# A change to a kernel

A Trainium2 kernel in raw Bass. Each change is traced through the code before it is run; then its result is given, and at the end why.

## The inputs

The reference program's inputs, by name, type and shape:

~~~text
x: float32 [4, 2048, 512]
ctx_1024: float32 [4, 77, 512]
L0_xattn_Wq: float32 [512, 512]
L0_xattn_Wo: float32 [512, 512]
L0_ffn_clip_x: float32 [1]
L0_ffn_clip_down: float32 [1]
L0_ffn_w_gate: float32 [1408, 512]
L0_ffn_w_up: float32 [1408, 512]
L0_ffn_w_down: float32 [512, 1408]
~~~

## The kernel

This version passes the check below. Parts that the changes do not touch are left out, as marked.

~~~python
from contextlib import ExitStack
import math
import numpy as np
import concourse.bass as bass
from concourse import mybir
P = 128
F32 = mybir.dt.float32
F32R = mybir.dt.float32r
BF16 = mybir.dt.bfloat16
F16 = mybir.dt.float16
I8 = mybir.dt.int8
ACT = mybir.ActivationFunctionType
ALU = mybir.AluOpType
AX = mybir.AxisListType
RMAX = bass.bass_isa.ReduceOp.max
BATCH, SEQ, D = 4, 2048, 512
KEYS = 77
HEADS = 16
DH = D // HEADS
INNER = 1408
EPS = 1e-5
QMAX = 127.0
KT = D // P
HG = P // DH
GROUPS = D // P
TOK = 512
TT = TOK // P
BLOCKS = BATCH * SEQ // TOK
BPB = SEQ // TOK
# ... lines 30 to 33 left out
STEPS = 4 * BLOCKS
# ... lines 35 to 44 left out
def after(eng, sem, n, cap=STEPS):
    if isinstance(n, int):
        if n <= 0:
            return
        n = min(n, cap)
    eng.wait_ge(sem, n)
class Chain:
    def __init__(self, eng, sem):
        self.eng, self.sem, self.n, self.base = eng, sem, 0, 0
    def step(self, ins):
        ins.then_inc(self.sem, 1)
        self.n += 1
        self.eng.wait_ge(self.sem, self.base + self.n)
    def enter_loop(self, u, per_turn):
        self.before, self.per = self.base + self.n, per_turn
# ... lines 60 to 63 left out
def xattn_ffn(nc, x, xT_all, ctxT, WqT, WoT, clip_x, clip_down, w_gate, w_up, w_down, ident, headmask, negsel, out):
# ... lines 65 to 74 left out
    with ExitStack() as top:
        keep = lambda n, s, dt=F32: top.enter_context(nc.sbuf_tensor(n, s, dt))
        sem = lambda n: top.enter_context(nc.semaphore(n))
# ... lines 78 to 86 left out
        x1_out = [sem(f"x1_out{g}") for g in range(TT)]
        x1_in = [sem(f"e_x1_in{p}") for p in range(2)]
        gu_in = [sem(f"e_gu_in{n}") for n in range(len(GU_CHUNKS))]
        dn_in = sem("e_dn_in")
        ds_in = sem("ds_in")
# ... lines 92 to 118 left out
            expand(nc, x1_d, h_d, gu, c8, sg, x1, h, hmax, mom, spread, sig, wscale, id32, id16, x1_out, x1_in, gu_in)
            contract(nc, h_d, x1_d, out_t, gu, dn, hc8, y, h, x1, hmax, sig, dscale, id32, dn_in, ds_in)
class Item:
    def __init__(self, n):
        self.n, self.block, self.g = n, n // GROUPS, n % GROUPS
        self.par, self.batch, self.ring = self.block % 2, self.block // BPB, n % RINGQ
# ... lines 125 to 131 stand in the diff
    def __init__(self, i):
        self.i, self.raw = i, i % 2
        self.down = i >= 2 * IT
        self.row, c = divmod(i - 2 * IT, 2 * DCH) if self.down else (i, 0)
        self.measured = not self.down or c < DCH
        self.coded = not self.down or c >= DCH
# ... lines 138 to 141 left out
        self.scale = i if not self.down else 2 * IT + self.row
# ... lines 143 to 150 left out
def attend(nc, x_t, x_k, ctxT, WqT, WoT, clip_x, clip_down, w_gate, w_up, w_down, ident, headmask, negsel,
           x1_d, gu_d, dn_d, dsc_d, rs_d, id32, id16, wscale, dscale, sig, mom, spread, xT, wq, xs, xt32,
           gu, x1, dn, x1_out, x1_in, gu_in, dn_in, ds_in):
    PER = GROUPS * BPB
    NK = BATCH * KEYS
    xlnv, xr0, xrt, xrs, xlo, xhi, clip = spread
    m4 = mom[:].rearrange("p b t m -> p (b t) m")
    FRONT = slice(0, TILES - TT)
    mean, var, top, low = (m4[:, FRONT, k] for k in range(4))
    with ExitStack() as st:
        sb = lambda n, s, dt=F32: st.enter_context(nc.sbuf_tensor(n, s, dt))
        ps = lambda n, s, dt=F32: st.enter_context(nc.psum_tensor(n, s, dt))
        sem = lambda n: st.enter_context(nc.semaphore(n))
        wo = sb("a_wo", [P, 2, KT, D], F32R)
        xr = sb("a_xr", [P, TT, D])
        with ExitStack() as pro:
            wc32 = pro.enter_context(nc.sbuf_tensor("p_wc32", [P, KT, D], F32))
        qT = sb("a_qT", [P, RINGQ, 2, TOK], F32R)
        with ExitStack() as pro:
# ... lines 170 to 178 stand in the diff
        kbd = sb("a_kbd", [P, 2, GROUPS, HG, KEYS], F32R)
# ... lines 180 to 188 stand in the diff
        att = sb("a_att", [P, TOK])
        q32 = sb("a_q32", [P, 2, TOK])
        rsb = sb("a_rsb", [P, 2, TOK])
        mx = sb("a_mx", [P, TT, P])
        mT = sb("a_mT", [P, TOK], F32R)
        neg = sb("a_neg", [P, GROUPS])
        negw = sb("a_negw", [P, GROUPS, KEYS], F32R)
        ones = sb("a_ones", [KEYS, DH], F16)
        hmask = sb("a_hmask", [P, HG])
# ... lines 198 to 212 left out
        mv = sb("a_mv", [P, 2, TT, 2])
# ... lines 214 to 216 left out
        r0 = sb("a_r0", [P, TT])
        rt = sb("a_rt", [P, TT])
        rv = sb("a_rv", [P, TT])
        rs = sb("a_rs", [P, SQ])
        rsT = sb("a_rsT", [P, SQ])
        S = ps("a_S", [P, 4, 512])
        Q = ps("a_Q", [P, 512])
        O = ps("a_O", [P, 512])
        A = ps("a_A", [P, 512])
        DN = ps("a_DN", [P, 512])
        xs_in = [sem(f"a_xs_in{r}") for r in range(RINGS)]
        xt_in = [sem(f"a_xt_in{r}") for r in range(RINGX)]
        xr_in = [sem(f"a_xr_in{g}") for g in range(TT)]
        wq_in = [sem(f"a_wq_in{n}") for n in range(2)]
        rsb_in = [sem(f"a_rsb_in{n}") for n in range(2)]
        w_raw_in = [sem(f"w_raw_in{r}") for r in range(2)]
        w_turned = [sem(f"w_turned{r}") for r in range(2)]
        w_out = [sem(f"w_out{r}") for r in range(2)]
        ds_out, ds_turned = sem("w_ds_out"), sem("w_ds_turned")
# ... lines 236 to 243 stand in the diff
         summed, valued, ln_done, rcp_rdy, att_rdy, aT_h, aT_l, projected, x1_rdy, mom_rdy, wsum, centred,
         wc_hi, wc_lo, own_d, own_a) = (sem("a_" + n) for n in (
             "w_in", "c_in", "wo_hi", "wo_lo", "consts", "mx_zero", "statted", "r0_rdy", "rs_rdy", "rs_out", "r_turned", "rsb_rdy",
             "xT_h", "xT_l", "q_done", "q_scaled", "qT_h", "qT_l", "scored", "m_scored", "maxed", "m_turned", "mT_rdy", "exped",
             "summed", "valued", "ln_done", "rcp_rdy", "att_rdy", "aT_h", "aT_l", "projected", "x1_rdy", "mom_rdy", "wsum", "centred",
# ... lines 249 to 251 left out
        SLOTS = range(FIRST, STEPS + 9)
        def at(k, lag):
            return Item(k + lag) if 0 <= k + lag < STEPS else None
        def measured_at(k):
            return [Item(k + lag) for lag, lo, hi in STAT_LAGS if lo <= k + lag < hi]
        turn_of = {n.n: i for i, n in enumerate(n for k in SLOTS for n in measured_at(k))}
# ... lines 258 to 261 left out
        def row_stored_at(k):
            n = at(k, 6) if k == 2 else at(k, 7)
            return n if n and n.g == 0 and n.block > 1 and (n.block == 2) == (k == 2) else None
        def q_bank(n):
            return O if n in (1, 3, 5) else Q
        Q_FREE = (0, 0, 1, 2, 3, 4, 5)
        def projection(n):
            return O[:] if n.block < BLOCKS - 1 else S[:, n.g]
# ... lines 270 to 279 stand in the diff
                wqs = WqT.rearrange("(k p) d -> p k d", p=P)
                sp.dma_start(wq32[:, 0:2], wqs[:, 0:2]).then_inc(wq_in[0], 16)
                sp.dma_start(cx32[:], ctxT.rearrange("(k p) n -> p k n", p=P)).then_inc(cx_in, 16)
                sp.dma_start(wq32[:, 2:4], wqs[:, 2:4]).then_inc(wq_in[1], 16)
                for n in range(TT):
# ... lines 285 to 315 left out
                for k in SLOTS:
# ... lines 317 to 347 left out
                    if (n := row_stored_at(k)):
                        sp.wait_ge(rs_rdy, n.block + 1)
                        for q in range(0, P, SQ):
                            sp.dma_start(rs_d[n.block, :, q:q + SQ], rsT[q:q + TT]).then_inc(rs_out, 16)
                    if (n := row_stored_at(k - 1)):
                        sp.wait_ge(rs_out, 16 * (P // SQ) * (n.block - 1))
                        sp.wait_ge(q_scaled, n.n - TT)
                        sp.dma_start(rsb[:, n.par], rs_d[n.block:n.block + 1].rearrange("b t p -> b (t p)").to_broadcast([P, TOK])
                                     ).then_inc(rsb_in[n.par], 16)
                    c = k - (STEPS - 4)
                    if 0 <= c < len(GU_CHUNKS):
                        sp.wait_ge(q_done, STEPS)
# ... lines 360 to 363 left out
                    if 3 <= c < 5:
                        sp.wait_ge(statted, STEPS)
# ... lines 366 to 368 left out
                    if c == 5:
                        sp.wait_ge(xT_l, STEPS)
                        sp.wait_ge(statted, STEPS)
                        sp.dma_start(dn[:].rearrange("p r k n -> p r (k n)"), dn_d.rearrange("r p n -> p r n")).then_inc(dn_in, 16)
            @block.gpsimd
            def _(pool):
                own = Chain(pool, own_p)
                nc.gpsimd.memset(allones[:], 1.0).then_inc(consts, 1)
                nc.gpsimd.memset(epsb[:], EPS).then_inc(consts, 1)
                nc.gpsimd.memset(ebias[:], EXP_BITS * math.log(2.0)).then_inc(consts, 1)
                def spread_k(b, j):
                    nc.gpsimd.tensor_scalar(kbd[:, b % 2, :, j], kt[:, b, 0].bitcast(F32), hmask[:, j:j + 1], None,
                                            ALU.mult).then_inc(kbd_rdy, 1)
                for k in SLOTS:
                    for n in [n for n in (at(k, 8), at(k, 7)) if n and (n.block == 0) == (n.n == k + 8)]:
# ... lines 384 to 405 stand in the diff
                            nc.gpsimd.tensor_tensor(kt[:, :, 1, g], k32[:, g].rearrange("p (b k) -> p b k", b=BATCH),
                                                    kt[:, :, 0, g].bitcast(F32), ALU.subtract).then_inc(k_lo, 1)
                    if k == -5:
                        nc.gpsimd.memset(mx[:], 0.0).then_inc(mx_zero, 1)
                        nc.gpsimd.memset(ones[:], 1.0).then_inc(consts, 1)
                        pool.wait_ge(c_in, 16)
                        nc.gpsimd.tensor_copy(negw[:], neg[:].unsqueeze(2).to_broadcast([P, GROUPS, KEYS])).then_inc(consts, 1)
                        pool.wait_ge(mask_in, 16)
                        pool.wait_ge(k_hi, GROUPS)
                        for j in range(HG):
                            spread_k(0, j)
                    if 0 <= k < KT:
                        pool.wait_ge(wo_hi, k + 1)
                        nc.gpsimd.tensor_tensor(wo[:, 1, k], wo32[:, k], wo[:, 0, k].bitcast(F32), ALU.subtract).then_inc(wo_lo, 1)
                    b, j = k // PER + 1, k % PER - 4
                    if 0 <= j < HG and 1 <= b < BATCH:
                        after(pool, m_scored, PER * (b - 1))
                        spread_k(b, j)
                    if k == 8:
                        nc.gpsimd.tensor_copy(id16[:], id32[:])
                    if (w := weight(k - W_FIRST - 2)) and w.coded:
# ... lines 427 to 436 stand in the diff
                def root(b):
                    act.wait_ge(statted, block_measured(b))
                    nc.scalar.activation(lnv[:], mv[:, b % 2, :, 1], ACT.Ln, bias=epsb[:, 0:1]).then_inc(own_a, 1)
                    act.wait_ge(own_a, b + 1)
                    nc.scalar.activation(r0[:], lnv[:], ACT.Exp, scale=-0.5).then_inc(r0_rdy, 1)
# ... lines 442 to 452 stand in the diff
                for k in SLOTS:
                    done = at(k, -3)
# ... lines 455 to 467 stand in the diff
                    if done:
                        act.wait_ge(summed, done.n + 1)
                        after(act, att_rdy, done.n)
                        nc.scalar.activation(lnd[:], DN[:], ACT.Ln).then_inc(ln_done, 1)
                        act.wait_ge(ln_done, done.n + 1)
                        nc.scalar.activation(rcp[:], lnd[:], ACT.Exp, scale=-1.0).then_inc(rcp_rdy, 1)
                    if (n := at(k, 8)):
                        act.wait_ge(xt_in[n.n % RINGX], 16 * (n.n // RINGX + 1))
                        after(act, q_done, GROUPS * (n.block - 1))
                        nc.scalar.activation(xT[:, n.par, 0, n.g], xt32[:, n.n % RINGX], ACT.Copy).then_inc(xT_h, 1)
                    for n in measured_at(k):
# ... lines 479 to 482 left out
                    if k == -5:
                        for n in range(2):
                            act.wait_ge(centred, 2 * n + 2)
                            nc.scalar.activation(wq[:, 0, 2 * n:2 * n + 2], wc32[:, 2 * n:2 * n + 2], ACT.Copy).then_inc(wc_hi, 1)
                        for g in range(GROUPS):
                            act.wait_ge(k_done, g + 1)
                            nc.scalar.activation(kt[:, :, 0, g], S[:, g, 0:NK].rearrange("p (b k) -> p b k", b=BATCH), ACT.Copy).then_inc(k_hi, 1)
                        copy_factors(0)
                        nc.scalar.activation(k32[:], S[:, :, 0:NK], ACT.Copy).then_inc(k32_rdy, 1)
                        act.wait_ge(clip_in, 32)
                        nc.scalar.activation(esig[:], clips[:], ACT.Exp, scale=-1.0).then_inc(esig_rdy, 1)
                    if k == 0:
                        copy_factors(1)
                    if (n := at(k, 4)):
# ... lines 497 to 505 stand in the diff
                        act.wait_ge(xl_own, 1)
                        nc.scalar.activation(xr0[:, FRONT], xlnv[:, FRONT], ACT.Exp, scale=-0.5).then_inc(xr0_rdy, 1)
                    if -1 <= k < KT - 1:
                        act.wait_ge(w_in, 16)
                        nc.scalar.activation(wo[:, 0, k + 1], wo32[:, k + 1], ACT.Copy).then_inc(wo_hi, 1)
                    if (w := weight(k - W_FIRST - 1)) and w.coded:
                        act.wait_ge(w_raw_in[w.raw], 16 * (w.i // 2 + 1))
                        act.wait_ge(w_scaled, w.scale + 1)
                        after(act, w_cast, w.code - 1)
                        nc.scalar.activation(wc[:, w.ring, 0:w.width], wraw[:, w.raw, 0:w.width], ACT.Copy,
                                             scale=winv[:, w.scale:w.scale + 1]).then_inc(w_coded, 1)
                    if done:
                        act.wait_ge(att_rdy, done.n + 1)
                        nc.scalar.activation(aT[:, done.par, 0, done.g], att[:], ACT.Copy).then_inc(aT_h, 1)
            @block.vector
            def _(dve):
                own = Chain(dve, own_d)
                def measure(w):
                    dve.wait_ge(w_raw_in[w.raw], 16 * (w.i // 2 + 1))
                    col = slice(w.scale, w.scale + 1)
                    top = dmax[:, w.c:w.c + 1] if w.down else wmax[:, col]
                    nc.vector.tensor_reduce(top, wraw[:, w.raw, 0:w.width], AX.X, ALU.max, apply_absolute_value=True).then_inc(w_measured, 1)
                    if w.last:
                        dve.wait_ge(w_measured, 2 * IT + DCH * w.row + w.c + 1 if w.down else w.i + 1)
                        if w.down:
                            own.step(nc.vector.tensor_reduce(wmax[:, col], dmax[:], AX.X, ALU.max))
                        sc = dsc[:, w.row:w.row + 1] if w.down else wscale[:, col]
                        own.step(nc.vector.tensor_scalar(sc, wmax[:, col], 1.0 / QMAX, None, ALU.mult))
                        nc.vector.reciprocal(winv[:, col], sc).then_inc(w_scaled, 1)
                for k in SLOTS:
# ... lines 536 to 538 left out
                    if k == -5:
                        for n in range(2):
                            dve.wait_ge(wc_hi, n + 1)
                            nc.vector.tensor_tensor(wq[:, 1, 2 * n:2 * n + 2], wc32[:, 2 * n:2 * n + 2],
                                                    wq[:, 0, 2 * n:2 * n + 2].bitcast(F32), ALU.subtract).then_inc(wc_lo, 1)
# ... lines 544 to 547 left out
                    for n in measured_at(k):
# ... lines 549 to 558 left out
                        nc.vector.bn_aggr(mv[:, n.par, n.g], bst[:, i % 2]).then_inc(statted, 1)
                    if k == -6:
                        dve.wait_ge(wsum, 1)
                        for j in range(KT):
                            nc.vector.scalar_tensor_tensor(out=wc32[:, j], in0=A[:], scalar=-1.0 / D, in1=wq32[:, j],
                                                           op0=ALU.mult, op1=ALU.add).then_inc(centred, 1)
                    if (n := at(k, -8)):
# ... lines 566 to 568 left out
                        nc.vector.tensor_reduce(mom[:, n.block, n.g, 3:4], t, AX.X, ALU.min)
                        nc.vector.bn_aggr(mom[:, n.block, n.g, 0:2], bst1[:]).then_inc(mom_rdy, 1)
                    if k == STEPS + 3:
                        dve.wait_ge(mom_rdy, STEPS - TT)
                        own.step(nc.vector.reciprocal(clip[:], sig[:, 0:1]))
                        own.step(nc.vector.tensor_tensor(xhi[:, FRONT], top, mean, ALU.subtract))
                        own.step(nc.vector.tensor_tensor(xlo[:, FRONT], mean, low, ALU.subtract))
                        own.step(nc.vector.tensor_tensor(xhi[:, FRONT], xhi[:, FRONT], xlo[:, FRONT], ALU.max))
                        dve.wait_ge(xr0_rdy, 1)
                        own.step(nc.vector.scalar_tensor_tensor(out=xrt[:, FRONT], in0=var, scalar=EPS, in1=xr0[:, FRONT],
                                                                op0=ALU.add, op1=ALU.mult))
                        own.step(nc.vector.scalar_tensor_tensor(out=xrt[:, FRONT], in0=xrt[:, FRONT], scalar=-0.5, in1=xr0[:, FRONT],
                                                                op0=ALU.mult, op1=ALU.mult))
                        own.step(nc.vector.scalar_tensor_tensor(out=xrs[:, FRONT], in0=xrt[:, FRONT], scalar=1.5, in1=xr0[:, FRONT],
                                                                op0=ALU.add, op1=ALU.mult))
                        own.step(nc.vector.tensor_tensor(xhi[:, FRONT], xhi[:, FRONT], xrs[:, FRONT], ALU.mult))
                        own.step(nc.vector.tensor_scalar(xrs[:, FRONT], xrs[:, FRONT], clip[:, 0:1], QMAX, ALU.mult, ALU.mult))
                    if (w := weight(k - W_FIRST - 1)) and w.measured:
                        measure(w)
                    for n in measured_at(k - 1):
                        if n.g == TT - 1 and n.block > 2:
# ... lines 590 to 595 stand in the diff
                        if n.n in (0, TT):
                            dve.wait_ge(rsb_rdy, n.block + 1)
                        if n.block > 1:
                            dve.wait_ge(rsb_in[n.par], 16 * (n.block // 2))
                        nc.vector.tensor_tensor(q32[:, n.n % 2], q_bank(n.n)[:], rsb[:, n.par], ALU.mult).then_inc(q_scaled, 1)
                    if (n := at(k, 3)):
                        dve.wait_ge(m_scored, n.n + 1)
                        if n.n == 0:
                            dve.wait_ge(mx_zero, 1)
                        after(dve, m_turned, n.block)
                        nc.vector.tensor_reduce(mx5[:, :, :, n.g], S[:, :, 0:HG * KEYS].rearrange("p t (h k) -> p t h k", h=HG),
                                                AX.X, ALU.max).then_inc(maxed, 1)
                    done = at(k, -3)
                    if done:
# ... lines 610 to 631 stand in the diff
                        after(dve, r_turned, n.block)
                        dve.wait_ge(r0_rdy, n.block + 1)
                        own.step(nc.vector.tensor_tensor(rt[:], r0[:], r0[:], ALU.mult))
                        own.step(nc.vector.scalar_tensor_tensor(out=rt[:], in0=mv[:, n.par, :, 1], scalar=EPS, in1=rt[:],
                                                                op0=ALU.add, op1=ALU.mult))
                        own.step(nc.vector.tensor_scalar(rt[:], rt[:], -0.5, 1.5, ALU.mult, ALU.add))
                        if n.block < 2:
                            nc.vector.tensor_tensor(rs[:, 0:TT], rt[:], r0[:], ALU.mult).then_inc(rs_rdy, 1)
                        else:
                            own.step(nc.vector.tensor_tensor(rs[:, 0:TT], rt[:], r0[:], ALU.mult))
                            nc.vector.transpose(rsT[:], rs[:]).then_inc(rs_rdy, 1)
# ... lines 643 to 645 left out
                    if (n := at(k, -7)):
# ... lines 647 to 650 left out
                        nc.vector.tensor_tensor_reduce(t, projection(n), t, 1.0, -3.0e38, ALU.add, ALU.max,
                                                       mom[:, n.block, n.g, 2:3]).then_inc(x1_rdy, 1)
            @block.tensor
            def _(pe):
                pe.wait_ge(consts, 1)
                for _ in range(WARM_LOADS):
                    nc.tensor.matmul(Q[:, 0:P], allones[:], allones[:], start=True, stop=True)
                def sum_w(j):
                    mm = nc.tensor.matmul(A[:], allones[:], wq32[:, j], start=(j == 0), stop=(j == KT - 1))
# ... lines 660 to 669 left out
                for g in range(GROUPS // 2):
                    project_k(g, 0)
                pe.wait_ge(wq_in[1], 16)
                sum_w(2)
                sum_w(3)
                for g in range(GROUPS):
                    for j in range(KT):
                        if j > 0 or g >= GROUPS // 2:
# ... lines 678 to 686 stand in the diff
                def turn_rs(b):
                    pe.wait_ge(centred, KT)
# ... lines 689 to 696 stand in the diff
                def turn_maxima(n):
                    after(pe, maxed, n.n + 4)
                    if n.block == 0:
# ... lines 700 to 706 stand in the diff
                def maximum(n):
                    if n:
                        after(pe, exped, n.n - 4)
                        after(pe, maxed, n.n)
                        if n.n % PER == 0:
                            pe.wait_ge(kbd_rdy, HG * (n.batch + 1))
                            pe.wait_ge(k32_rdy, 1)
                        pe.wait_ge(qT_h, n.n + 1)
                        for t in range(TT):
                            mm = nc.tensor.matmul(S[:, t, 0:HG * KEYS], qT[:, n.ring, 0, P * t:P * (t + 1)],
                                                  kbd[:, n.batch % 2, n.g].rearrange("p h k -> p (h k)"), start=True, stop=True)
# ... lines 718 to 727 stand in the diff
                        after(pe, att_rdy, n.n)
                        for part in range(2):
# ... lines 730 to 737 stand in the diff
                        for h in range(HG):
                            cols = slice(P * n.g + DH * h, P * n.g + DH * (h + 1))
                            mm = nc.tensor.matmul(A[DH * h:DH * (h + 1)], v[:, 0, n.batch, cols], pl[:, h], start=False, stop=True)
                        mm.then_inc(valued, 1)
                def project(n):
                    if n:
                        after(pe, wo_lo, KT)
                        after(pe, mT_rdy, min((n.n + 10) // 4, BLOCKS))
                        after(pe, aT_l, n.n - n.g + 4)
                        if n.block < BLOCKS - 1:
                            after(pe, x1_rdy, n.n)
                        ins = 0
                        for ap, wp in ((0, 0), (0, 1), (1, 0)):
                            for j in range(KT):
                                mm = nc.tensor.matmul(projection(n), aT[:, n.par, ap, j, P * n.g:P * (n.g + 1)], wo[:, wp, j],
# ... lines 753 to 755 left out
                for k in SLOTS:
                    now = at(k, -2)
                    if now:
                        after(pe, maxed, now.n + 5)
                        after(pe, exped, now.n)
                        pe.wait_ge(mT_rdy, now.block + 1)
                        pe.wait_ge(qT_l, now.n + 1)
                        if now.n == 0:
                            pe.wait_ge(consts, 5)
                            pe.wait_ge(k_lo, GROUPS)
                        for kp, qp in ((0, 0), (0, 1), (1, 0)):
                            for h in range(HG):
                                rows = slice(DH * h, DH * (h + 1))
                                nc.tensor.matmul(S[0:KEYS, h], kt[rows, now.batch, kp, now.g], qT[rows, now.ring, qp],
                                                 start=(kp + qp == 0), stop=False)
                        for h in range(HG):
# ... lines 772 to 779 stand in the diff
                        turn_rs(0)
                    if (n := at(k, 4)):
                        pe.wait_ge(xT_h, GROUPS * (n.block + 1))
                        after(pe, q_scaled, Q_FREE[n.n] if n.n < len(Q_FREE) else n.n)
                        if n.n == 0:
                            pe.wait_ge(wc_hi, 2)
                        ins = 0
                        for wp, xp in ((0, 0), (1, 0), (0, 1)):
                            if n.n == 0 and wp == 1:
                                pe.wait_ge(wc_lo, 2)
                            if xp == 1:
                                pe.wait_ge(xT_l, GROUPS * (n.block + 1))
                            for j in range(KT):
                                mm = nc.tensor.matmul(q_bank(n.n)[:], wq[:, wp, j, P * n.g:P * (n.g + 1)], xT[:, n.par, xp, j],
                                                      start=(ins == 0), stop=(ins == 3 * KT - 1))
                                ins += 1
                        mm.then_inc(q_done, 1)
                    if k == 0:
                        turn_rs(1)
                    if k % 4 == 1 and (n := at(k, -1)) and n.block == 0:
# ... lines 800 to 810 stand in the diff
                pe.wait_ge(gu_in[0], 32)
                for _ in range(WARM_LEFT):
                    nc.tensor.matmul(Q[:], gu[:, 0, 0], gu[:, 0].rearrange("p k n -> p (k n)"), start=True, stop=True)
def expand(nc, x1_d, h_d, gu, c8, sg, x1, h, hmax, mom, spread, sig, wscale, id32, id16, x1_out, x1_in, gu_in):
    GU = 3
    with ExitStack() as st:
        sb = lambda n, s, dt=F32: st.enter_context(nc.sbuf_tensor(n, s, dt))
        ps = lambda n, s, dt=F32: st.enter_context(nc.psum_tensor(n, s, dt))
        sem = lambda n: st.enter_context(nc.semaphore(n))
        lnv, r0, rt, rs, lo, hi, clip = spread
        REST = slice(TILES - TT, TILES)
# ... lines 822 to 831 left out
        s_eps, s_r0, s_tmax, s_gmax, s_own, s_aown, s_scale = (sem("x_" + n) for n in (
            "eps", "r0", "tmax", "gmax", "own", "aown", "scale"))
        h_out = [sem(f"e_h_out{p}") for p in range(2)]
        cT_rdy = [sem(f"e_cT_rdy{p}") for p in range(2)]
        coded, cast, first_cast, first_turned, first_even, first_odd, gated, upped, silued, h_rdy, h_maxed, s_acc = (sem("e_" + n) for n in (
# ... lines 837 to 851 left out
        with nc.Block() as block:
# ... lines 853 to 882 left out
            def _(act):
                def code(u, p, t):
# ... lines 885 to 892 left out
                    nc.scalar.activation(c8[:, p, t], x1[:, p, t], ACT.Identity, bias=xadd[:, bass.ds(b * TT + t, 1)],
                                         scale=xmul[:, bass.ds(b * TT + t, 1)]).then_inc(coded, 1)
                    if t == TT - 1 and b > 0:
                        act.wait_ge(coded, (b + 1) * TT)
                        nc.scalar.activation(cb[:, p], c8[:, p], ACT.Copy).then_inc(cast, 1)
                def blk(u, p):
                    b = 2 * u + p
                    for t in range(IT):
# ... lines 901 to 905 left out
                        nc.scalar.activation(sg[:, s], G[:, t % GU], ACT.Silu, scale=gus[:, t:t + 1]).then_inc(silued, 1)
# ... lines 907 to 911 left out
                nc.scalar.activation(r0[:, REST], lnv[:, REST], ACT.Exp, scale=-0.5).then_inc(s_r0, 1)
# ... lines 913 to 917 left out
                for k in (1, 3):
                    nc.scalar.activation(cT[:, 0, k], T[:, k % 2, TOK * (k // 2):TOK * (k // 2 + 1)], ACT.Copy).then_inc(first_odd, 1)
                run(act, blk)
            @block.vector
            def _(dve):
                own = Chain(dve, s_own)
                nc.vector.memset(epsb[:], EPS).then_inc(s_eps, 1)
# ... lines 925 to 935 left out
                nc.vector.tensor_reduce(tmax[:], hi[:], AX.X, ALU.max).then_inc(s_tmax, 1)
# ... lines 937 to 940 left out
                for a, z in ((0, TT), (TT, TILES)):
                    own.step(nc.vector.tensor_scalar(xmul[:, a:z], rs[:, a:z], inv[:, 0:1], None, ALU.mult))
                    nc.vector.scalar_tensor_tensor(out=xadd[:, a:z], in0=mean[:, a:z], scalar=-1.0, in1=xmul[:, a:z],
                                                   op0=ALU.mult, op1=ALU.mult).then_inc(s_scale, 1)
# ... lines 945 to 952 left out
                def blk(u, p):
                    b = 2 * u + p
                    for t in range(IT):
# ... lines 956 to 966 left out
                        nc.vector.scalar_tensor_tensor(out=h[:, place(u, p), t], in0=U[:, t % GU], scalar=gus[:, IT + t:IT + t + 1],
                                                       in1=sg[:, s], op0=ALU.mult, op1=ALU.mult).then_inc(h_rdy, 1)
# ... lines 969 to 975 left out
                    nc.vector.tensor_reduce(hm[:, p, IT - 1:IT], h[:, place(u, p), IT - 1], AX.X, ALU.max,
                                            apply_absolute_value=True).then_inc(h_maxed, 1)
# ... lines 978 to 1029 left out
def contract(nc, h_d, x1_d, out_t, gu, dn, c8, y, h, x1, hmax, sig, dscale, id32, dn_in, ds_in):
    with ExitStack() as st:
        sb = lambda n, s, dt=F32: st.enter_context(nc.sbuf_tensor(n, s, dt))
        ps = lambda n, s, dt=F32: st.enter_context(nc.psum_tensor(n, s, dt))
        sem = lambda n: st.enter_context(nc.semaphore(n))
# ... lines 1035 to 1040 left out
        s_tmax, s_gmax, s_hinv, s_own = (sem("h_" + n) for n in ("tmax", "gmax", "hinv", "own"))
        h_in = [[sem(f"c_h_in{n}{b}") for b in range(NH)] for n in range(2)]
        x1_in = [sem(f"c_x1_in{r}") for r in range(4)]
        y_out = [sem(f"c_y_out{r}") for r in range(4)]
        last_out = sem("c_last_out")
        coded, cast, downed, scaled, added, last_added = (sem("c_" + n) for n in (
# ... lines 1047 to 1054 left out
        HALF = D // 2
# ... lines 1056 to 1061 left out
        with nc.Block() as block:
            @block.sync
            def _(sp):
# ... lines 1065 to 1078 left out
                for e in range(2):
                    cols = slice(HALF * e, HALF * (e + 1))
                    sp.wait_ge(last_added, TT + e)
                    sp.dma_start(out_t[ORDER[LAST], :, TT - 1, cols], ring(LAST)[:, TT - 1, cols]).then_inc(last_out, 16)
# ... lines 1083 to 1089 left out
            def _(pool):
                for k in range(LAST):
                    residual_in(pool, k)
                    for t in range(TT):
                        i = k * TT + t
                        pool.wait_ge(scaled, i + 1)
                        nc.gpsimd.tensor_tensor(ring(k)[:, t], ring(k)[:, t], stage(i), ALU.add).then_inc(added, 1)
            @block.scalar
            def _(act):
# ... lines 1099 to 1104 left out
                for k in range(BLOCKS):
# ... lines 1106 to 1108 left out
                    for lo, hi in pieces(k):
                        if k >= NH:
                            act.wait_ge(h_in[CH.index((lo, hi))][k % NH], 16 * (k // NH))
                        nc.scalar.activation(c8[:, k % 2, lo:hi], h[:, BUFFER[k], lo:hi], ACT.Copy, scale=hinv[:, 0:1]).then_inc(coded, 1)
# ... lines 1113 to 1118 left out
            def _(dve):
# ... lines 1120 to 1125 left out
                def scale(k):
                    for t in range(TT):
# ... lines 1128 to 1132 left out
                        nc.vector.tensor_tensor(stage(i), Y[:, TT * (k % 2) + t], dscale[:], ALU.mult).then_inc(scaled, 1)
                        if k == LAST:
# ... lines 1135 to 1137 left out
                            nc.vector.tensor_tensor(ring(k)[:, t], ring(k)[:, t], stage(i), ALU.add).then_inc(last_added, 1)
                            dve.wait_ge(last_added, t + 1)
                    if k == LAST:
                        t = TT - 1
                        dve.wait_ge(added, LAST * TT)
                        for e in range(2):
                            i = k * TT + t + e
                            cols = slice(HALF * e, HALF * (e + 1))
                            dve.wait_ge(downed, i + 1)
                            nc.vector.tensor_tensor(stage(TILES - 1)[:, cols], half(e), dscale[:, cols], ALU.mult).then_inc(scaled, 1)
                            dve.wait_ge(scaled, i + 1)
                            nc.vector.tensor_tensor(ring(k)[:, t, cols], ring(k)[:, t, cols], stage(TILES - 1)[:, cols], ALU.add).then_inc(last_added, 1)
                            dve.wait_ge(last_added, t + e + 1)
                nc.vector.tensor_reduce(tmax[:], hmax[:].rearrange("p a t -> p (a t)"), AX.X, ALU.max).then_inc(s_tmax, 1)
# ... lines 1152 to 1155 left out
                nc.vector.reciprocal(hinv[:], sh[:]).then_inc(s_hinv, 1)
# ... lines 1157 to 1214 left out
~~~

## The check

Each version is built for the chip and then run in the instruction-level simulator with its race detector on. The run must end, and the outputs must be finite and agree with the reference within bounds. A version can fail by a data race, a semaphore race, a deadlock, NaN or inf, wrong values, a read of memory that it has not written, or a refusal by the build. The simulator fills memory that was never written with NaN and refuses most reads of bytes that still belong to an earlier tile. The race detector takes semaphore waits and drains, with what follows from them, as order. Queue order serves between TensorE's matmuls and transposes, except in the row-tile case below; on another engine it does not order a compute instruction's write after an earlier compute instruction's read, whatever the distance. It also counts as data races, when nothing orders them, two engines on one PSUM bank and 32-partition quadrant, reads included; two matmuls from different row tiles of one tiling mode into one bank and quadrant; and two Pool instructions in which different Q7 cores both read or both write the same 16 partitions, the cores being counted from each operand's start partition. A wait on an engine's compute instruction covers its earlier compute instructions. Most reads of SBUF or PSUM bytes last written under another tensor's name are refused, padding included.

## Change 1, to the kernel above

~~~diff
--- before.py
+++ after.py
@@ -125,7 +125,8 @@
 RINGQ = 7
 RINGS, RINGX = 3, 4
 EXP_BITS, V_BITS = 11, 12
-BY_DVE = 2
+EARLY, LATE = 7, 60
+V_SLOTS = (2, 3, 4, 6)
 SQ = 32
 STAT_LAGS = ((9, 0, TT), (8, TT, 2 * TT), (9, 2 * TT, 3 * TT), (11, 3 * TT, STEPS))
 class Step:
@@ -170,9 +171,10 @@
             tmp = lambda n, s, dt=F32: pro.enter_context(nc.sbuf_tensor(n, s, dt))
             wq32 = tmp("p_wq32", [P, KT, D])
             cx32 = tmp("p_cx32", [P, KT, NK])
+            allones = tmp("p_allones", [P, P])
             k32 = tmp("p_k32", [P, GROUPS, NK])
+            tmp("p_pad", [P, 480])
             ks = tmp("p_ks", [P, GROUPS, NK])
-            allones = tmp("p_allones", [P, P])
         aT = sb("a_aT", [P, 2, 2, KT, TOK], F32R)
         pr = sb("a_pr", [KEYS, HG, TOK])
         kt = sb("a_kt", [P, BATCH, 2, GROUPS, KEYS], F32R)
@@ -180,9 +182,7 @@
         ph = sb("a_ph", [KEYS, HG, TOK], F16)
         pl = sb("a_pl", [KEYS, HG, TOK], F16)
         v = sb("a_v", [KEYS, 2, BATCH, D], F16)
-        kmax = sb("a_kmax", [P, GROUPS, BATCH])
-        sv = sb("a_sv", [P, GROUPS, BATCH])
-        iv = sb("a_iv", [P, GROUPS, BATCH])
+        kmax, sv, iv = (sb("a_" + n, [P, 1]) for n in ("kmax", "sv", "iv"))
         ebias = sb("a_ebias", [KEYS, 1])
         lnd = sb("a_lnd", [P, TOK])
         rcp = lnd
@@ -236,8 +236,8 @@
         cx_in, id_in, mask_in, clip_in, k_done, k_hi, k_lo, kbd_rdy, v_done, esig_rdy = (sem("p_" + n) for n in (
             "cx_in", "id_in", "mask_in", "clip_in", "k_done", "k_hi", "k_lo", "kbd_rdy", "v_done", "esig_rdy"))
         xl_own, xr0_rdy, k32_rdy = sem("a_xl_own"), sem("a_xr0_rdy"), sem("a_k32_rdy")
-        p_hi, p_lo_v, p_lo_p, v_hi, v_lo, iv_rdy, k_scaled, rt_rdy, own_p = (sem("a_" + n) for n in (
-            "p_hi", "p_lo_v", "p_lo_p", "v_hi", "v_lo", "iv_rdy", "k_scaled", "rt_rdy", "own_p"))
+        ph_a, ph_b, pl_a, pl_b, v_hi, v_lo, iv_rdy, k_scaled, rt_rdy, own_p = (sem("a_" + n) for n in (
+            "ph_a", "ph_b", "pl_a", "pl_b", "v_hi", "v_lo", "iv_rdy", "k_scaled", "rt_rdy", "own_p"))
         w_measured, w_scaled, w_coded, w_cast = (sem("w_" + n) for n in ("measured", "scaled", "coded", "cast"))
         (w_in, c_in, wo_hi, wo_lo, consts, mx_zero, statted, r0_rdy, rs_rdy, rs_out, r_turned, rsb_rdy,
          xT_h, xT_l, q_done, q_scaled, qT_h, qT_l, scored, m_scored, maxed, m_turned, mT_rdy, exped,
@@ -270,10 +270,10 @@
         def weight(i):
             return Step(i) if 0 <= i < WSTEPS else None
         def v_bank(b):
-            return A if b == 0 else DN
+            return A if b == 0 else O
         def max_bank(block):
             return A if block == 0 else O
-        ON_DVE, ON_POOL = slice(0, BY_DVE), slice(BY_DVE, HG)
+        HA, HB = slice(0, HG // 2), slice(HG // 2, HG)
         with nc.Block() as block:
             @block.sync
             def _(sp):
@@ -384,22 +384,18 @@
                         pool.wait_ge(xT_h, n.n + 1)
                         nc.gpsimd.tensor_tensor(xT[:, n.par, 1, n.g], xt32[:, n.n % RINGX], xT[:, n.par, 0, n.g].bitcast(F32),
                                                 ALU.subtract).then_inc(xT_l, 1)
-                    for n in measured_at(k - 1):
-                        if n.g == TT - 1 and n.block > 2:
-                            pool.wait_ge(r0_rdy, n.block + 1)
-                            pool.wait_ge(rs_rdy, n.block)
-                            own.step(nc.gpsimd.tensor_scalar(rv[:], mv[:, n.par, :, 1], EPS, None, ALU.add))
-                            own.step(nc.gpsimd.tensor_tensor(rt[:], r0[:], r0[:], ALU.mult))
-                            own.step(nc.gpsimd.tensor_tensor(rt[:], rv[:], rt[:], ALU.mult))
-                            own.step(nc.gpsimd.tensor_scalar(rt[:], rt[:], -0.5, 1.5, ALU.mult, ALU.add))
-                            nc.gpsimd.tensor_tensor(rs[:, 0:TT], rt[:], r0[:], ALU.mult).then_inc(rt_rdy, 1)
-                    if (n := at(k, -4)):
+                    if (n := at(k, -4)) and n.n < STEPS - 1:
                         pool.wait_ge(aT_h, n.n + 1)
                         nc.gpsimd.tensor_tensor(aT[:, n.par, 1, n.g], att[:], aT[:, n.par, 0, n.g].bitcast(F32),
                                                 ALU.subtract).then_inc(aT_l, 1)
                     for n in [n for n in (at(k, 4), at(k, 3)) if n and (n.n <= 5) == (n.n == k + 4)]:
                         pool.wait_ge(qT_h, n.n + 1)
                         nc.gpsimd.tensor_tensor(qT[:, n.ring, 1], q32[:, n.n % 2], qT[:, n.ring, 0].bitcast(F32), ALU.subtract).then_inc(qT_l, 1)
+                    if (n := at(k, -2)) and n.n < LATE:
+                        pool.wait_ge(ph_b, n.n + 1)
+                        pool.wait_ge(pl_a, n.n + 1)
+                        after(pool, valued, n.n)
+                        nc.gpsimd.tensor_tensor(pl[:, HB], pr[:, HB], ph[:, HB], ALU.subtract).then_inc(pl_b, 1)
                     if k == -1:
                         pool.wait_ge(k32_rdy, 1)
                         for g in range(GROUPS):
@@ -427,10 +423,15 @@
                         pool.wait_ge(w_coded, w.code + 1)
                         after(pool, w_turned[w.ring], 16 * (w.code // 2), 1 << 30)
                         nc.gpsimd.tensor_copy(wb[:, w.ring, 0:w.width], wc[:, w.ring, 0:w.width]).then_inc(w_cast, 1)
-                    if (n := at(k, -2)):
-                        pool.wait_ge(p_hi, 2 * n.n + 2)
-                        after(pool, valued, n.n)
-                        nc.gpsimd.tensor_tensor(pl[:, ON_POOL], pr[:, ON_POOL], ph[:, ON_POOL], ALU.subtract).then_inc(p_lo_p, 1)
+                    for n in measured_at(k):
+                        if n.g == TT - 1 and n.block > 2:
+                            pool.wait_ge(r0_rdy, n.block + 1)
+                            pool.wait_ge(rs_rdy, n.block)
+                            own.step(nc.gpsimd.tensor_scalar(rv[:], mv[:, n.par, :, 1], EPS, None, ALU.add))
+                            own.step(nc.gpsimd.tensor_tensor(rt[:], r0[:], r0[:], ALU.mult))
+                            own.step(nc.gpsimd.tensor_tensor(rt[:], rv[:], rt[:], ALU.mult))
+                            own.step(nc.gpsimd.tensor_scalar(rt[:], rt[:], -0.5, 1.5, ALU.mult, ALU.add))
+                            nc.gpsimd.tensor_tensor(rs[:, 0:TT], rt[:], r0[:], ALU.mult).then_inc(rt_rdy, 1)
             @block.scalar
             def _(act):
                 nc.scalar.preload_act_table_set("natural_log_exp_and_others")
@@ -442,11 +443,6 @@
                 def copy_factors(b):
                     act.wait_ge(r_turned, b + 1)
                     nc.scalar.activation(rsb[:, b], A[:], ACT.Copy).then_inc(rsb_rdy, 1)
-                def scale_k(b):
-                    act.wait_ge(iv_rdy, 1)
-                    for g in range(GROUPS):
-                        cols = slice(KEYS * b, KEYS * (b + 1))
-                        nc.scalar.activation(ks[:, g, cols], k32[:, g, cols], ACT.Copy, scale=iv[:, g, b:b + 1]).then_inc(k_scaled, 1)
                 def copy_v(b):
                     act.wait_ge(v_done, b + 1)
                     nc.scalar.activation(v[:, 0, b], v_bank(b)[0:KEYS], ACT.Copy).then_inc(v_hi, 1)
@@ -455,13 +451,17 @@
                     now = at(k, -2)
                     if now:
                         act.wait_ge(scored, now.n + 1)
-                        after(act, p_lo_v, now.n)
-                        after(act, p_lo_p, now.n)
+                        after(act, pl_a, now.n)
+                        after(act, pl_b, now.n)
                         nc.scalar.activation(pr[:], S[0:KEYS], ACT.Exp, scale=SM_SCALE, bias=ebias[:, 0:1]).then_inc(exped, 1)
                         act.wait_ge(exped, now.n + 1)
                         after(act, valued, now.n)
-                        for heads in (ON_DVE, ON_POOL):
-                            nc.scalar.activation(ph[:, heads], pr[:, heads], ACT.Copy).then_inc(p_hi, 1)
+                        if now.n >= EARLY:
+                            nc.scalar.activation(ph[:, HA], pr[:, HA], ACT.Copy).then_inc(ph_a, 1)
+                        nc.scalar.activation(ph[:, HB], pr[:, HB], ACT.Copy).then_inc(ph_b, 1)
+                    if k == V_SLOTS[0]:
+                        act.wait_ge(iv_rdy, 1)
+                        nc.scalar.activation(ks[:], k32[:], ACT.Copy, scale=iv[:, 0:1]).then_inc(k_scaled, 1)
                     if k % 4 == 1 and (n := at(k, -1)):
                         act.wait_ge(m_turned, n.block + 1)
                         nc.scalar.activation(mT[:], max_bank(n.block)[:], ACT.Copy).then_inc(mT_rdy, 1)
@@ -497,9 +497,8 @@
                         after(act, scored, n.n - RINGQ + 1)
                         act.wait_ge(q_scaled, n.n + 1)
                         nc.scalar.activation(qT[:, n.ring, 0], q32[:, n.n % 2], ACT.Copy).then_inc(qT_h, 1)
-                    if -2 <= k < BATCH - 2:
-                        scale_k(k + 2)
-                        copy_v(k + 2)
+                    if k in V_SLOTS:
+                        copy_v(V_SLOTS.index(k))
                     if k == STEPS + 3:
                         act.wait_ge(mom_rdy, STEPS - TT)
                         nc.scalar.activation(xlnv[:, FRONT], var, ACT.Ln, bias=epsb[:, 0:1]).then_inc(xl_own, 1)
@@ -590,6 +589,22 @@
                             dve.wait_ge(rt_rdy, n.block - 2)
                             dve.wait_ge(rs_out, 16 * (P // SQ) * (n.block - 2))
                             nc.vector.transpose(rsT[:], rs[:]).then_inc(rs_rdy, 1)
+                    if k == V_SLOTS[0]:
+                        dve.wait_ge(k32_rdy, 1)
+                        own.step(nc.vector.tensor_reduce(kmax[:], k32[:].rearrange("p g n -> p (g n)"), AX.X, ALU.max,
+                                                         apply_absolute_value=True))
+                        own.step(nc.vector.tensor_scalar(sv[:], kmax[:], 0.5 ** V_BITS, 1.0e-30, ALU.mult, ALU.max))
+                        nc.vector.reciprocal(iv[:], sv[:]).then_inc(iv_rdy, 1)
+                    if (n := at(k, -2)):
+                        after(dve, valued, n.n)
+                        if n.n < EARLY:
+                            dve.wait_ge(exped, n.n + 1)
+                            nc.vector.tensor_copy(ph[:, HA], pr[:, HA]).then_inc(ph_a, 1)
+                        dve.wait_ge(ph_a, n.n + 1)
+                        nc.vector.tensor_tensor(pl[:, HA], pr[:, HA], ph[:, HA], ALU.subtract).then_inc(pl_a, 1)
+                        if n.n >= LATE:
+                            dve.wait_ge(ph_b, n.n + 1)
+                            nc.vector.tensor_tensor(pl[:, HB], pr[:, HB], ph[:, HB], ALU.subtract).then_inc(pl_b, 1)
                     if (n := at(k, 4)):
                         dve.wait_ge(q_done, n.n + 1)
                         after(dve, qT_l, n.n - 1)
@@ -610,22 +625,16 @@
                         dve.wait_ge(rcp_rdy, done.n + 1)
                         dve.wait_ge(valued, done.n + 1)
                         after(dve, aT_l, done.n)
-                        nc.vector.scalar_tensor_tensor(out=att[:], in0=A[:], scalar=sv[:, done.g, done.batch:done.batch + 1],
-                                                       in1=rcp[:], op0=ALU.mult, op1=ALU.mult).then_inc(att_rdy, 1)
-                    if (n := at(k, -2)):
-                        dve.wait_ge(p_hi, 2 * n.n + 1)
-                        after(dve, valued, n.n)
-                        nc.vector.tensor_tensor(pl[:, ON_DVE], pr[:, ON_DVE], ph[:, ON_DVE], ALU.subtract).then_inc(p_lo_v, 1)
-                    if k == -3:
-                        dve.wait_ge(k32_rdy, 1)
-                        own.step(nc.vector.tensor_reduce(kmax[:].rearrange("p g b -> p (g b)"),
-                                                         k32[:].rearrange("p g (b k) -> p (g b) k", b=BATCH),
-                                                         AX.X, ALU.max, apply_absolute_value=True))
-                        own.step(nc.vector.tensor_scalar(sv[:], kmax[:], 0.5 ** V_BITS, 1.0e-30, ALU.mult, ALU.max))
-                        nc.vector.reciprocal(iv[:], sv[:]).then_inc(iv_rdy, 1)
-                    if -2 <= k < BATCH - 2:
-                        dve.wait_ge(v_hi, k + 3)
-                        nc.vector.tensor_tensor(v[:, 1, k + 2], v_bank(k + 2)[0:KEYS], v[:, 0, k + 2], ALU.subtract).then_inc(v_lo, 1)
+                        nc.vector.scalar_tensor_tensor(out=att[:], in0=A[:], scalar=sv[:, 0:1], in1=rcp[:],
+                                                       op0=ALU.mult, op1=ALU.mult).then_inc(att_rdy, 1)
+                        if done.n == STEPS - 1:
+                            dve.wait_ge(aT_h, STEPS)
+                            nc.vector.tensor_tensor(aT[:, done.par, 1, done.g], att[:], aT[:, done.par, 0, done.g].bitcast(F32),
+                                                    ALU.subtract).then_inc(aT_l, 1)
+                    if k in V_SLOTS:
+                        b = V_SLOTS.index(k)
+                        dve.wait_ge(v_hi, b + 1)
+                        nc.vector.tensor_tensor(v[:, 1, b], v_bank(b)[0:KEYS], v[:, 0, b], ALU.subtract).then_inc(v_lo, 1)
                     for n in measured_at(k):
                         if n.g < TT - 1 or n.block > 2:
                             continue
@@ -678,9 +687,12 @@
                             project_k(g, j)
                 def project_v(b):
                     if b == 0:
-                        pe.wait_ge(rsb_rdy, 1)
-                    pe.wait_ge(k_scaled, GROUPS * (b + 1))
-                    after(pe, v_lo, b if b > 1 else 0)
+                        pe.wait_ge(mT_rdy, 1)
+                    pe.wait_ge(k_scaled, 1)
+                    pe.wait_ge(q_scaled, 6)
+                    after(pe, v_lo, b)
+                    if b == BATCH - 1:
+                        pe.wait_ge(mT_rdy, 2)
                     for g in range(GROUPS):
                         mm = nc.tensor.transpose(v_bank(b)[0:KEYS, P * g:P * (g + 1)], ks[:, g, KEYS * b:KEYS * (b + 1)], id32[:])
                     mm.then_inc(v_done, 1)
@@ -689,8 +701,6 @@
                     pe.wait_ge(id_in, 16)
                     pe.wait_ge(rs_rdy, b + 1)
                     after(pe, rsb_rdy, b)
-                    if b == 1:
-                        pe.wait_ge(v_lo, 1)
                     for t in range(TT):
                         mm = nc.tensor.transpose(A[:, P * t:P * (t + 1)], rs[:, t:t + 1].to_broadcast([P, P]), id32[:])
                     mm.then_inc(r_turned, 1)
@@ -700,7 +710,7 @@
                         pe.wait_ge(rsb_rdy, 2)
                     else:
                         after(pe, x1_rdy, n.n - 6)
-                        pe.wait_ge(q_scaled, 6)
+                        pe.wait_ge(v_lo, BATCH if n.block > 1 else BATCH - 1)
                     for t in range(TT):
                         mm = nc.tensor.transpose(max_bank(n.block)[:, P * t:P * (t + 1)], mx[:, t], id32[:])
                     mm.then_inc(m_turned, 1)
@@ -718,10 +728,10 @@
                         mm.then_inc(m_scored, 1)
                 def attend_values(n):
                     if n:
-                        if n.n == 0:
-                            pe.wait_ge(v_lo, BATCH)
-                            pe.wait_ge(mT_rdy, 1)
-                        pe.wait_ge(p_hi, 2 * n.n + 2)
+                        if n.n % PER == 0:
+                            pe.wait_ge(v_lo, n.batch + 1)
+                        pe.wait_ge(ph_a, n.n + 1)
+                        pe.wait_ge(ph_b, n.n + 1)
                         after(pe, ln_done, n.n)
                         for h in range(HG):
                             nc.tensor.matmul(DN[DH * h:DH * (h + 1)], ones[:], ph[:, h], start=True, stop=False)
@@ -730,8 +740,8 @@
                             for h in range(HG):
                                 cols = slice(P * n.g + DH * h, P * n.g + DH * (h + 1))
                                 nc.tensor.matmul(A[DH * h:DH * (h + 1)], v[:, part, n.batch, cols], ph[:, h], start=(part == 0), stop=False)
-                        pe.wait_ge(p_lo_v, n.n + 1)
-                        pe.wait_ge(p_lo_p, n.n + 1)
+                        pe.wait_ge(pl_a, n.n + 1)
+                        pe.wait_ge(pl_b, n.n + 1)
                         for h in range(HG):
                             mm = nc.tensor.matmul(DN[DH * h:DH * (h + 1)], ones[:], pl[:, h], start=False, stop=True)
                         mm.then_inc(summed, 1)
@@ -772,8 +782,7 @@
                             rows = slice(DH * h, DH * (h + 1))
                             mm = nc.tensor.matmul(S[0:KEYS, h], negw[rows, now.g], mT[rows], start=False, stop=True)
                         mm.then_inc(scored, 1)
-                    if k != STEPS + 2:
-                        attend_values(at(k, -3))
+                    attend_values(at(k, -3))
                     if k % 4 == 1 and (n := at(k, -1)) and n.block > 0:
                         turn_maxima(n)
                     if k == -4:
@@ -800,11 +809,9 @@
                         turn_maxima(n)
                     if at(k, 4):
                         maximum(at(k, 3))
-                    if -2 <= k < BATCH - 2:
-                        project_v(k + 2)
+                    if k in V_SLOTS:
+                        project_v(V_SLOTS.index(k))
                     project(at(k, -7))
-                    if k == STEPS + 2:
-                        attend_values(at(k, -3))
                     if not at(k, 4):
                         maximum(at(k, 3))
                 pe.wait_ge(q_scaled, STEPS)
~~~

### Trace

1. Hunks in order.
- Constants: `BY_DVE` goes; `EARLY, LATE = 7, 60` and `V_SLOTS = (2, 3, 4, 6)` come.
- Prologue tensors: `allones` is moved, a 480-float `p_pad` is added, and `ks` is last.
- `kmax`, `sv`, `iv` become [P, 1].
- Semaphores `ph_a/ph_b/pl_a/pl_b` replace `p_hi/p_lo_v/p_lo_p`.
- `v_bank(b)`: A for b=0, O (formerly DN) for the others. Head halves become `HA`, `HB`.
- Pool: the `rs` refinement moves to `measured_at(k)`, `pl_b` moves up, and the last `aT_l` is dropped.
- Act: `copy_v` goes to `V_SLOTS`, one `ks` activation is used, and `ph_a` comes only from item 7 on.
- DVE: `kmax` chain at k=2; `ph_a` for n<7; `pl_a`; `pl_b` for n>=60; last `aT_l`; `v_lo` in `V_SLOTS`.
- PE: new waits in `project_v`, `turn_maxima` and `attend_values`; a `v_lo` wait leaves `turn_rs`; `attend_values` at STEPS+2 returns to its usual place.

2. Prologue bytes, relative to the start: wq32 0-8192, cx32 to 13120, allones to 13632, k32 to 18560, pad to 20480, ks to 25408. `aT` is 2*2*4*512*4 = 32768 bytes and appears laid over them from offset 0. Does an `aT` write hit live `ks`? Bytes 20480-25408 are par 1, part 0, g 2-3 and par 1, part 1, g 0. Those are items 6 and 7 (k=9, 10) and the low part of item 4 (Pool, k=8). The last `ks` read is `project_v(3)` at k=6, covered by `v_done`, `v_hi` and the later `aT_h`. k32 meets the low part of item 2 first (Pool k=6), behind `aT_h` 3, which follows the `ks` activation on Act at k=2. The overlay closes.

3. Deadlock at k=2? PE scores item 0, then does Q for item 6, then `maximum(5)`, then `project_v(0)`. The last waits for `mT_rdy` 1 (Act k=1), `k_scaled` 1 and `q_scaled` 6 (DVE k=1). Act at k=2 does `exped`, `ph_b`, waits for `iv_rdy`, then `ks`. DVE does the `kmax` chain before `ph_a`, needing only `k32_rdy`. No cycle. `attend_values(0)` at k=3 needs `v_lo` 1 from DVE k=2, and that also exists.

4. Semaphores with changing producers. `ph_a` comes from DVE for items 0-6 and Act from 7. Act's item 7 follows `exped` 8, which follows `after(act, pl_a, 7)`, and `pl_a` 7 follows DVE's `ph_a` 7. `pl_b` passes from Pool to DVE at 60: DVE waits for `ph_b` 61, which follows Act's wait for `pl_b` 60. The last `aT_l` is incremented by DVE after `after(dve, aT_l, 63)`. All are single-valued handovers.

5. Scaling: `iv[:, 0:1]` multiplies every k32 column by its partition's factor. The transpose puts partition p in column P*g+p of `v`, and the output in `A` returns to partition p, where `sv[:, 0:1]` restores it. Types and [P, 1] operands are legal, and the values are consistent.

6. Pool refinement at k for block 3: item 15 has lag 11, so k=4. It waits for `r0_rdy` 4 and `rs_rdy` 3; the latter is DVE's block 2 at k=2. DVE at k=5 waits for `rt_rdy` 1. For block 4 (k=8), `rs_rdy` 4 is DVE k=5. It closes.

7. Bank O, users in PE order up to `project(0)`: Q items 1, 3, 5 (k=-3, -1, 1); V b=1 (k=3), b=2 (k=4); maxima of block 1 (k=5); V b=3 (k=6); `project(0)` (k=7); later, among others, maxima of block 2 (k=9).
- k=3: `pe.wait_ge(q_scaled, 6)` covers DVE's reads of Q.
- k=4: `after(pe, v_lo, b)` gives 2.
- k=5: `pe.wait_ge(v_lo, ... BATCH - 1)` gives 3, so b=2 has been read.
- k=6: `v_lo` 3 and `mT_rdy` 2 cover the maxima copy.
- k=9: `v_lo` 4.

8. The remaining pair is V b=3 and `project(0)`. Is the matmul into `projection(n)` = `O[:]` after DVE's `nc.vector.tensor_tensor(v[:, 1, b], v_bank(b)[0:KEYS], v[:, 0, b], ALU.subtract).then_inc(v_lo, 1)` with b=3? The waits of `project(0)` are `wo_lo` KT, `mT_rdy` min(10//4, BLOCKS) = 2, `aT_l` 0-0+4 = 4, and `x1_rdy` 0, which returns at once.
- `aT_l` 4 is Pool's item 3 at k=7, behind `aT_h` 4.
- `aT_h` 4 is Act's last printed instruction at k=6, behind `copy_v(3)` and `att_rdy` 4. Act's read of O is therefore covered.
- `att_rdy` 4 is DVE's item 3 at k=6. The `if k in V_SLOTS` block stands after it on DVE. The wait covers earlier DVE instructions, not this later one.

9. Could another PE wait up to `project(0)` at k=7 cover it? Scoring item 5 waits for `maxed` 10, which is DVE's item 9 at k=6, before `att`. `attend_values(4)` waits for `ph_a`, `ph_b`, `pl_a`, `pl_b` 5; DVE's `pl_a` 5 is at k=6, before `att`. It also waits for `ln_done` 4 and `att_rdy` 4, and 4 % 16 is not 0, so there is no `v_lo` wait. Q for item 11 waits for `q_scaled` 11, DVE item 10 at k=6, again before. `maximum(10)` waits for `exped` 6, `maxed` 10 and `qT_h` 11. `exped` 6 is Act's first work at k=7 and waits for `pl_a` 5 and `pl_b` 5, again DVE k=6 before `att`. There is no turn of maxima at k=7.

10. Does Pool bring a later DVE event? Before `aT_l` 4 at k=7 it waits for `xT_h` 15, made by Act at k=6. At k=6 `measured_at` gives item 17 with g=1, so no `rt` chain. Its weight cast waits for `w_coded`, whose `w_scaled` comes from `measure`, placed before `att` on DVE. Act's left-out lines in `measured_at` cannot be quoted; the printed `root` waits for `statted`, and DVE's aggregates of k=6 also precede `att`. No printed wait carries the end of DVE k=6.

11. The access therefore has PE writing O on all 128 partitions while DVE may still read O on partitions 0-76, in the same bank and quadrants. By the Trainium skill's PSUM page, TensorE and VectorE on one bank and quadrant at once collide, and the hardware neither arbitrates nor stalls. In practice DVE may finish first, because its subtract needs only `v_hi` 4 and starts soon after `att`. The check wants an order from waits, and none is found.

12. Remaining places. A for b=0: maxima block 0 are covered by `mT_rdy` 1, and `attend_values(0)` waits for `v_lo` 1. The tail `attend_values(63)` at k=66 runs before `project(59)`, whose `aT_l` 60 is independent of it. Both close.

13. Weighing: layout, handovers and progress hold. The one fault found is the unordered PE write to O in `project(0)` against DVE's fourth `v_lo` read. It is missing on every schedule as an ordering edge, and values and termination look sound otherwise. The forecast is a data race on PSUM bank O.

Verdict before the run: it fails with a data race (chance of passing: 17 in 100).

### Result

The version failed with a data race.

~~~text
PsumBankConflict: PSUM bank conflict (core 0): PE WRITE(a_O) and the earlier DVE READ(a_O) both use PSUM bank 5, partitions 0-31, and nothing orders them: the earlier instruction is DVE instruction #108 and engine PE is only synchronized with DVE instructions through #107.
Prior Instruction I-3791 : DVE TensorTensor wait:S[a_v_hi]>=4 out=[dt.float16@a_v_set+3584:[[4096, 77], [1, 512]]] in=[dt.float32@a_O_set:[[512, 77], [1, 512]], dt.float16@a_v_set+1536:[[4096, 77], [1, 512]]] op=AluOpType.subtract  update:S[a_v_lo]++1
Current Instruction I-6225 :  PE Matmult wait:S[a_aT_l]>=4 out=[dt.float32@a_O_set:[[512, 128], [1, 512]]] in=[dt.float32r@a_wo_set:[[4096, 128], [1, 512]], dt.float32r@a_aT_set:[[8192, 128], [1, 128]]] start_tensor_calc=True stop_tensor_calc=False tile_size=(128, 128) tile_position=(0, 0) 
~~~

## Trying a fix

Step 8 found it. The earlier read, DVE #108, is the `v_lo` subtract with `v_hi` 4; I-6225, waiting for `aT_l` 4, is the first matmul of `project(0)`. PE knows DVE only through #107. The repair can supply `v_lo` BATCH before that matmul, in `project`.

~~~diff
--- before.py
+++ after.py
@@ -753,4 +753,6 @@
                     if n:
                         after(pe, wo_lo, KT)
+                        if n.n == 0:
+                            pe.wait_ge(v_lo, BATCH)
                         after(pe, mT_rdy, min((n.n + 10) // 4, BLOCKS))
                         after(pe, aT_l, n.n - n.g + 4)
~~~

The wait for `v_lo` 4 puts DVE's last read of O before `project(0)`. It cannot block: that subtract stands at k=6 and needs `v_hi` 4 and `valued` 4, both fed by PE work of k=6. No later increment of `v_lo` exists, and space does not change. The maxima and the other value slots already have their waits. What remains is a fault hidden behind the first stop, perhaps in the `aT` overlay or the tail. Chance of passing: 86 in 100.

The patched version passed the check.

The run confirms that this one wait cures the fault: the check passes, with no second fault and no deadlock. It gives up only the chance for `project(0)` to start while DVE still subtracts the fourth value block; the change stays whole. The `BATCH` case of the `v_lo` wait in `turn_maxima` now asks for nothing new, and the printed lines show no other place to mend. The patched version was not run on a chip.

## Why change 1 failed

The deciding rule, stated by the check, is that two engines on one PSUM bank and 32-partition quadrant need an order. Before the change V stayed out of `O`, and `attend_values(0)` held `pe.wait_ge(v_lo, BATCH)`. Whether the two accesses overlap on a chip is not run: the Act copy and Pool subtract delay PE, but nothing orders the pair.

The trace in hindsight. The forecast was right. Step 8 decided it, by placing the b=3 subtract after the `att` that `att_rdy` 4 covers, and step 9 supported it. Step 9 is wrong where it gives `pl_b` 5 to DVE: it is Pool's at k=6, and the DVE semaphore that this subtract waits for is `pl_a` 5, which is before `att`, so the conclusion stands. Step 10 rested partly on left-out lines, Act's part of `measured_at` and the value of `W_FIRST`; the message settles it with "only synchronized with DVE instructions through #107". Step 2 assumed where `aT` lies over the prologue tensors. The pass of the patched version shows no fault there, but does not confirm the offsets. It also bears out the verdict of steps 3 and 13 that progress holds and that this was the one fault. The message confirms the pair but reports only partitions 0-31 of step 11's 0-76.

To carry over. When a change moves a PSUM tenant to another bank, list that bank's users in issue order and check that waits, or what follows from them, put each user after the earlier accesses of the other engines to the same quadrants. A wait on the last access or on a later compute instruction of its engine serves. A semaphore from an earlier instruction of the same engine, like `att_rdy` here, does not cover a read issued after it.
